# A change to a kernel

A Trainium2 kernel in raw Bass for eight cores. Each change is traced through the code before it is run; then its result is given, and at the end why.

## The inputs

From the reference program:

~~~python
kernel_name = 'mk_prb_d1_jaxref_2048_850e49'
def setup_inputs(seed: int = 0):
    np.random.seed(seed)
    _w = jnp.asarray
    def _L0_attn_setup():
        import jax, jax.numpy as jnp
        import numpy as np
        EMBED_DIM = 2048
        NUM_HEADS = 16
        HEAD_DIM = EMBED_DIM // NUM_HEADS
        KV_C = 512
        Q_C = 1536
        B, S = (2, 2048)
        SCALE = 1.0 / np.sqrt(HEAD_DIM)
        key = jax.random.key(seed)
        ks = jax.random.split(key, 6)
        init = lambda k, shape: jax.random.normal(k, shape, dtype=jnp.float32) / np.sqrt(shape[1])
        return {'x': jax.random.normal(ks[0], (B, S, EMBED_DIM), dtype=jnp.float32), 'w_dq': init(ks[1], (Q_C, EMBED_DIM)), 'w_uq': init(ks[2], (NUM_HEADS * HEAD_DIM, Q_C)), 'w_dkv': init(ks[3], (KV_C, EMBED_DIM)), 'w_ukv': init(ks[4], (2 * NUM_HEADS * HEAD_DIM, KV_C)), 'w_out': init(ks[5], (EMBED_DIM, EMBED_DIM))}
    _L0_attn_in = _L0_attn_setup()
    def _L0_ffn_setup():
        import jax, jax.numpy as jnp
        import numpy as np
        EPS = 1e-05
        def _weight_quant(w):
            scale = jnp.clip(jnp.mean(jnp.abs(w)), EPS, None)
            wq = jnp.clip(jnp.round(w / scale), -1.0, 1.0) * scale
            return w + jax.lax.stop_gradient(wq - w)
        def _act_quant(x):
            scale = 127.0 / jnp.clip(jnp.max(jnp.abs(x), axis=-1, keepdims=True), EPS, None)
            xq = jnp.clip(jnp.round(x * scale), -128.0, 127.0) / scale
            return x + jax.lax.stop_gradient(xq - x)
        def _bitlinear(x, w):
            return jnp.einsum('...i,oi->...o', _act_quant(x), _weight_quant(w))
        key = jax.random.key(seed)
        k1, k2, k3, k4 = jax.random.split(key, 4)
        d_model, d_ffn = (2048, 8192)
        B, S = (4, 2048)
        x = jax.random.normal(k1, (B, S, d_model), dtype=jnp.float32)
        w_gate = jax.random.normal(k2, (d_ffn, d_model), dtype=jnp.float32) * d_model ** (-0.5)
        w_up = jax.random.normal(k3, (d_ffn, d_model), dtype=jnp.float32) * d_model ** (-0.5)
        w_down = jax.random.normal(k4, (d_model, d_ffn), dtype=jnp.float32) * d_ffn ** (-0.5)
        return {'x': x, 'w_gate': w_gate, 'w_up': w_up, 'w_down': w_down}
    _L0_ffn_in = _L0_ffn_setup()
    _d = {
        "L0_attn_x": _L0_attn_in["x"],
        "L0_attn_w_dq": _L0_attn_in["w_dq"],
        "L0_attn_w_uq": _L0_attn_in["w_uq"],
        "L0_attn_w_dkv": _L0_attn_in["w_dkv"],
        "L0_attn_w_ukv": _L0_attn_in["w_ukv"],
        "L0_attn_w_out": _L0_attn_in["w_out"],
        "L0_ffn_w_gate": _L0_ffn_in["w_gate"],
        "L0_ffn_w_up": _L0_ffn_in["w_up"],
        "L0_ffn_w_down": _L0_ffn_in["w_down"],
    }
    _x0 = _d["L0_attn_x"]
    _d["L0_attn_x"] = jax.random.normal(jax.random.fold_in(jax.random.key(seed), 1), (2, 4096, 2048), dtype=_x0.dtype)
    del _x0
    return _d
~~~

## The kernel

This version passes the check below. Parts that the changes do not touch are left out, as marked.

~~~python
import math
import contextlib
import numpy as np
import ml_dtypes
import concourse.bass as bass
import concourse.mybir as mybir
from concourse.bass_utils import run_bass_kernel_spmd
F32 = mybir.dt.float32
BF16 = mybir.dt.bfloat16
F16 = mybir.dt.float16
I32 = mybir.dt.int32
I16 = mybir.dt.int16
AF = mybir.ActivationFunctionType
ALU = mybir.AluOpType
AX = mybir.AxisListType.X
NCORES = 8
D = 2048
FD = 16
QCD = 12
KVCD = 4
HN = 16
FF = 8192
FH = FF // 128
NK = 4608
# ... lines 25 to 39 stand in the diff
    xo_d = nc.dram_tensor("xo", [NQ, D], F32, kind="ExternalInput").ap()
    wdq_d = nc.dram_tensor("wdqT", [D, 1536], F32, kind="ExternalInput").ap()
    wuq_d = nc.dram_tensor("wuqT", [1536, D], F32, kind="ExternalInput").ap()
    wdkv_d = nc.dram_tensor("wdkvT", [D, 512], F32, kind="ExternalInput").ap()
    wukv_d = nc.dram_tensor("wukvT", [512, 2 * D], F32, kind="ExternalInput").ap()
    wo_d = nc.dram_tensor("wot", [FD, 128, D], F32, kind="ExternalInput").ap()
    wg_d = nc.dram_tensor("wgt", [FH, 128, D], F32, kind="ExternalInput").ap()
# ... lines 47 to 56 stand in the diff
    xqs_d = nc.dram_tensor("xqs", [FD, 128, NQ], BF16).ap()
    def at(name, shape, dt, kb):
# ... lines 59 to 65 stand in the diff
            ("sums_c", [128, 48], F32), ("sumsq_c", [128, 48], F32), ("lnt0", [128, 48], F32),
            ("lnt1", [128, 48], F32), ("lnt2", [128, 48], F32), ("scq", [128, 8], F32),
            ("xnmax", [128, 8], F32), ("acc3", [128, 4], F32), ("thr", [128, 16], F32),
# ... lines 69 to 77 left out
    scq, xnmax, acc3, thr = small["scq"], small["xnmax"], small["acc3"], small["thr"]
    sgs, hmax, dscl, hlow = small["sgs"], small["hmax"], small["dscl"], small["hlow"]
    vec, identf, auxs, cpool = small["vec"], small["identf"], small["auxs"], small["cpool"]
    onesf, cids = small["onesf"], small["cids"]
# ... lines 82 to 84 left out
    ckv = at("ckv", [128, KVCD, NK], BF16, 8)
    wukv = at("wukv", [128, KVCD, 2 * D], BF16, 44)
    qfm = at("qfm", [128, HN, NQ], BF16, 76)
    otall = at("otall", [128, HN, NQ], BF16, 108)
# ... lines 89 to 94 left out
    xts = (xt0, xt1)
# ... lines 96 to 99 left out
    qu_h = at("qu_h", [128, D], F16, 172)
    qu_g = at("qu_g", [128, D], F32, 180)
# ... lines 102 to 112 stand in the diff
    sgrow = at("sgrow", [128, NQ], F32, 72)
    gs = at("gs", [128, 2, NQ], F32, 76)
# ... lines 115 to 144 stand in the diff
    def sem(name):
        return stack.enter_context(nc.semaphore(name))
    bar = sem("bar")
    c_in, c_set = sem("c_in"), sem("c_set")
    x_in = (sem("x_in0"), sem("x_in1"))
    w_in = (sem("w_in0"), sem("w_in1"))
    p_in = (sem("p_in0"), sem("p_in1"))
    p_v, p_s = sem("p_v"), sem("p_s")
    wdkv_c = sem("wdkv_c")
    ln_sq, ln_sum, ln_v, ln_var = sem("ln_sq"), sem("ln_sum"), sem("ln_v"), sem("ln_var")
    ln_ln, ln_rstd, ln_nb, xn_rdy = sem("ln_ln"), sem("ln_rstd"), sem("ln_nb"), sem("xn_rdy")
    tp_mm, tp_ev = sem("tp_mm"), sem("tp_ev")
    dkv_mm, dkv_ev = sem("dkv_mm"), sem("dkv_ev")
    xq_m, xq_sc, xq_u, xq_h, xq_v = sem("xq_m"), sem("xq_sc"), sem("xq_u"), sem("xq_h"), sem("xq_v")
# ... lines 159 to 166 stand in the diff
                                               sem("sg_mm"), sem("sg_row"))
    gw_in, uw_in = (sem("gw_in0"), sem("gw_in1")), (sem("uw_in0"), sem("uw_in1"))
    gt_s, ut_s, tg_v, tu_v = sem("gt_s"), sem("ut_s"), sem("tg_v"), sem("tu_v")
# ... lines 170 to 173 left out
    hx_t, hx_v, dg_v, row_mm, row_v = sem("hx_t"), sem("hx_v"), sem("dg_v"), sem("row_mm"), sem("row_v")
# ... lines 175 to 177 left out
    xo_in, ao_in = (sem("xo_in0"), sem("xo_in1")), (sem("ao_in0"), sem("ao_in1"))
    y_o = tuple(sem("y_o%d" % i) for i in range(4))
    def barrier(e, k):
# ... lines 181 to 188 stand in the diff
        return hqi[0][:, n, :] if n < 48 else hqi[1][:, n - 48, :]
# ... lines 190 to 200 stand in the diff
            if h2 == 1:
                e.wait_ge(wdkv_c, 1)
# ... lines 203 to 213 left out
        for n in range(8):
            cc, h2 = divmod(n, 2)
# ... lines 216 to 220 left out
        for n in range(QCD + FD):
            src, nch, col = (wdq_d, FD, n) if n < QCD else (wuq_d, QCD, n - QCD)
            if n >= 2:
                e.wait_ge(wst_c, n - 1)
# ... lines 225 to 240 stand in the diff
                e.wait_ge(hs_o[n], 256)
                e.wait_ge(hm_v, 2 * FH)
# ... lines 243 to 278 left out
        for oc in range(4, FD):
# ... lines 280 to 284 left out
    def pool_prog(e):
# ... lines 286 to 307 left out
        for k in range(32):
            if k >= 2:
                e.wait_ge(p_s, 20 + k - 1)
# ... lines 311 to 321 stand in the diff
            e.wait_ge(h_v, n + 1)
            e.dma_start(out=hs_d[n], in_=hst[:, n % 4, :]).then_inc(hs_o[n % 4], 16)
        for oc in range(FD):
# ... lines 325 to 329 left out
        for oc in range(FD):
# ... lines 331 to 334 left out
    def act_prog(e):
        def ln_tile(it, own):
# ... lines 337 to 353 left out
            a = e.activation(out=xntb[:, it % 2, :], in_=buf[:], func=AF.Identity, scale=lnt1[:, c], bias=lnt2[:, c])
            if own:
# ... lines 356 to 362 stand in the diff
        for it in range(NQT):
            ln_tile(NKC + it, True)
            e.wait_ge(xq_sc, it + 1)
            e.activation(out=qu_u[:], in_=xnof[:, it % 2, :], func=AF.Identity, scale=scq[:, it:it + 1],
                         bias=F16B).then_inc(xq_u, 1)
# ... lines 368 to 372 left out
        for qc in range(QCD):
            e.wait_ge(p_in[0], 16 * (26 + qc + 1))
            e.activation(out=pd0[:], in_=pd0[:], func=AF.Abs, accum_out=acc_col(44 + qc)).then_inc(p_s, 1)
# ... lines 376 to 396 stand in the diff
                e.activation(out=twi[:, st % 3, 0, :], in_=gst[:, st % 2, :], func=AF.Identity, scale=thr[:, 0:1]
                             ).then_inc(gt_s, 1)
                e.wait_ge(uw_in[st % 2], 16 * (st // 2 + 1))
# ... lines 400 to 420 left out
        for m in range(16, FH):
            if m >= 22:
# ... lines 423 to 434 stand in the diff
        def ln_small(it):
            c = slice(it, it + 1)
# ... lines 437 to 448 left out
        def abs_sum(buf, slot, ready, k):
            e.wait_ge(p_in[slot], ready)
            e.reduce_sum(out=acc_col(k), in_=buf[:], axis=AX, apply_absolute_value=True).then_inc(p_v, 1)
# ... lines 452 to 496 left out
        for n in range(QCD + FD):
# ... lines 498 to 503 left out
            for half in range(2):
                e.wait_ge(qp_mm, 2 * n + half + 1)
                dst = qcfm[:, n, half * 512:(half + 1) * 512] if n < QCD else \
# ... lines 507 to 523 stand in the diff
            e.tensor_scalar(out=thr[:, 6:7], in0=auxs[:, 8:9], scalar1=1.0 / 127.0, scalar2=None, op0=ALU.mult
                            ).then_inc(sc_v, 1)
            e.tensor_scalar(out=thr[:, 8:9], in0=auxs[:, 9:10], scalar1=1.0 / 127.0, scalar2=None, op0=ALU.mult
# ... lines 527 to 532 left out
            e.tensor_scalar(out=sgs[:], in0=xnmax[:], scalar1=thr[:, 6:7], scalar2=None, op0=ALU.mult
                            ).then_inc(sc_v, 1)
            e.wait_ge(sc_v, 11)
            e.reciprocal(out=hlow[:], in_=hlow[:]).then_inc(sc_v, 1)
# ... lines 537 to 603 stand in the diff
                    e.tensor_copy(out=hmx[:], in_=hst[:, 0, :]).then_inc(hm_v, 1)
                    e.tensor_copy(out=hmn[:], in_=hst[:, 0, :]).then_inc(hm_v, 1)
# ... lines 606 to 610 left out
        e.scalar_tensor_tensor(out=hmx[:], in0=hmn[:], scalar=-1.0, in1=hmx[:], op0=ALU.mult, op1=ALU.max
                               ).then_inc(hm_v, 1)
        def ao_evac(oc):
# ... lines 614 to 620 stand in the diff
                e.wait_ge(ao_o[0], 128)
                e.wait_ge(ao_o[1], 128)
            e.tensor_tensor(out=hqint(n), in0=hst[:, n % 4, :], in1=qrow[:], op=ALU.mult).then_inc(hq_v, 1)
# ... lines 624 to 626 left out
        def clip2(m):
# ... lines 628 to 634 stand in the diff
        e.tensor_scalar(out=vec[:, 1, :], in0=vec[:, 0, :], scalar1=1.0 / 127.0, scalar2=None, op0=ALU.mult
                        ).then_inc(hx_v, 1)
        e.tensor_tensor(out=vec[:, 3, :], in0=vec[:, 0, :], in1=xnmax[:], op=ALU.mult).then_inc(hx_v, 1)
        e.wait_ge(hx_v, 4)
        e.reciprocal(out=vec[:, 2, :], in_=vec[:, 1, :]).then_inc(hx_v, 1)
# ... lines 640 to 642 left out
        for t in range(8):
            e.tensor_scalar(out=dgh[:, t, :], in0=identf[:], scalar1=vec[:, 2, t:t + 1], scalar2=None,
                            op0=ALU.mult).then_inc(dg_v, 1)
        for t in range(8):
            e.tensor_scalar(out=dgd[:, t, :], in0=identf[:], scalar1=vec[:, 3, t:t + 1], scalar2=None,
# ... lines 648 to 655 stand in the diff
                ao_evac(oc)
# ... lines 657 to 683 left out
        for oc in range(4):
# ... lines 685 to 693 left out
        for oc in range(4, FD):
# ... lines 695 to 698 left out
    def pe_prog(e):
        def transposes(src, base):
            for fc in range(FD):
                if base + fc >= 4:
# ... lines 703 to 709 stand in the diff
            e.wait_ge(xn_rdy, it + 1)
            transposes(xntb[:, it % 2, :], 16 * it)
            if sl == 3:
                e.wait_ge(tp_ev, 16 * (it + 1))
                for cc in range(KVCD):
                    if gi >= 1:
                        e.wait_ge(dkv_ev, 4 * (gi - 1) + cc + 1)
                    for fc in range(FD):
                        mm = e.matmul(out=banks[cc], lhsT=wdkv[:, fc, cc * 128:(cc + 1) * 128],
# ... lines 719 to 729 left out
        for n in range(QCD + FD):
# ... lines 731 to 734 left out
            for half in range(2):
# ... lines 736 to 738 left out
                src = xnofm if n < QCD else qcfm
                for fc in range(nch):
                    mm = e.matmul(out=banks[i % 4], lhsT=wst_b[:, n % 2, fc, :],
# ... lines 742 to 834 stand in the diff
                                      rhs=xqfm[:, fc, half * 512:(half + 1) * 512],
                                      start=(fc == 0), stop=(fc == FD - 1))
                mm.then_inc((g_mm, u_mm)[gu], 1)
        def out_proj(oc):
            e.wait_ge(wo_in[oc % 6], 16 * (oc // 6 + 1))
            if oc >= 2:
# ... lines 841 to 847 stand in the diff
        e.wait_ge(h_v, FH - 1)
# ... lines 849 to 863 stand in the diff
            out_proj(oc)
        e.wait_ge(ao_v, FD)
        e.wait_ge(row_v, 2)
        for b in range(16):
            e.wait_ge(dq_v, b + 1)
            for hc in range(4 * b, 4 * b + 4):
                e.wait_ge(hq_s, hc + 1)
                for o in range(4):
                    for half in range(2):
                        mm = e.matmul(out=banks[2 * o + half], lhsT=td1[:, b % 2, hc % 4, o, :],
                                      rhs=hq(hc)[:, half * 512:(half + 1) * 512], start=(hc == 0), stop=(hc == FH - 1))
            mm.then_inc(d1_mm, 1)
        for oc in range(4, FD):
# ... lines 877 to 900 left out
            pool_prog(nc.gpsimd)
# ... lines 902 to 913 stand in the diff
def kernel(L0_attn_x, L0_attn_w_dq, L0_attn_w_uq, L0_attn_w_dkv, L0_attn_w_ukv,
# ... lines 915 to 929 left out
    wdt = np.ascontiguousarray(np.concatenate([wd1, wd2], axis=0))
# ... lines 931 to 952 stand in the diff
~~~

## The check

Each version is built for the chip and then run in the instruction-level simulator with its race detector on. The run must end, and the outputs must be finite and agree with the reference within bounds. A version can fail by a data race, a semaphore race, a deadlock, NaN or inf, wrong values, a read of memory that it has not written, or a refusal by the build. The simulator fills memory that was never written with NaN and refuses most reads of bytes that still belong to an earlier tile.

## Change 1, to the kernel above

~~~diff
--- before.py
+++ after.py
@@ -25,15 +25,26 @@
 NKC = 36
 NQ = 1024
 NQT = 8
-HPG = 2
-NGRP = HN // HPG
 SCALE = 1.0 / math.sqrt(128.0)
 F16B = 1536.0
 EPS = 1e-5
 EXPB = -5.0
+MASKED = -30000.0
 KB = 1024
 SB0 = 16512
 NW = float(D) * FF
+TILES = [0, 4, 1, 5, 2, 6, 3, 7] + list(range(8, NKC))
+def fills_of(h):
+    ks = [("k", h + 1, kt) for kt in range(9)] if h + 1 < HN else []
+    p = h // 2 + 1
+    vs = [("v", p, 9 * (h % 2) + i) for i in range(9)] if 2 * p < HN else []
+    return [f for pair in zip(ks, vs) for f in pair] if vs else ks
+FIRST_FILLS = [f for i in range(9) for f in (("k", 0, i), ("v", 0, 2 * i), ("v", 0, 2 * i + 1))]
+FILL_BASE = [len(FIRST_FILLS)]
+for _h in range(HN):
+    FILL_BASE.append(FILL_BASE[-1] + len(fills_of(_h)))
+FILL_NO = {f: i + 1 for i, f in enumerate(FIRST_FILLS + [f for h in range(HN) for f in fills_of(h)])}
+NFILL = FILL_BASE[-1]
 def build_nc():
     nc = bass.Bass("TRN2", target_bir_lowering=False)
     xk_d = nc.dram_tensor("xk", [NK, D], F32, kind="ExternalInput").ap()
@@ -47,10 +58,10 @@
     wu_d = nc.dram_tensor("wut", [FH, 128, D], F32, kind="ExternalInput").ap()
     wd_d = nc.dram_tensor("wdt", [FH, 128, D], F32, kind="ExternalInput").ap()
     xot_d = nc.dram_tensor("xot", [FD, 128, NQ], F32, kind="ExternalInput").ap()
-    masks_d = nc.dram_tensor("masks", [512, 512], BF16, kind="ExternalInput").ap()
+    masks_d = nc.dram_tensor("masks", [128, 128], BF16, kind="ExternalInput").ap()
     ones_d = nc.dram_tensor("onesc", [128, 128], BF16, kind="ExternalInput").ap()
     ident_d = nc.dram_tensor("identc", [128, 128], BF16, kind="ExternalInput").ap()
-    cid_d = nc.dram_tensor("cidc", [1, 4], I32, kind="ExternalInput").ap()
+    cid_d = nc.dram_tensor("cidc", [1, 8], I32, kind="ExternalInput").ap()
     y_d = nc.dram_tensor("y", [D, NQ], F32, kind="ExternalOutput").ap()
     hs_d = nc.dram_tensor("hs", [FH, 128, NQ], F32).ap()
     aos_d = nc.dram_tensor("aos", [FD, 128, NQ], BF16).ap()
@@ -59,7 +70,8 @@
         return nc.alloc_sbuf_tensor_at(name, shape, dt, offset=SB0 + int(kb * KB))
     identb = at("identb", [128, 128], BF16, 0)
     onesb = at("onesb", [128, 128], BF16, 0.25)
-    masksb = at("masksb", [128, 4, 512], BF16, 0.5)
+    masksb = at("masksb", [128, 128], BF16, 206)
+    qcur = at("qcur", [128, 2, NQ], BF16, 0.5)
     small = {}
     off = 4.5 * KB
     for name, shape, dt in (
@@ -102,11 +114,12 @@
     wst_f = at("wst_f", [128, 2, D], F32, 148)
     wst_b = at("wst_b", [128, 2, FD, 128], BF16, 164)
     qcfm = at("qcfm", [128, QCD, NQ], BF16, 172)
-    kg = at("kg", [128, HPG, NK], BF16, 140)
-    vg = at("vg", [128, NKC, HPG * 128], BF16, 158)
-    ptile = at("ptile", [128, 2, HPG, 512], BF16, 176)
-    recip_s = at("recip_s", [128, 1024], F32, 180)
-    rep_s = at("rep_s", [128, 2, 512], F32, 184)
+    kg = at("kg", [128, 2, NK], BF16, 140)
+    vg = at("vg", [128, 2, NKC, 256], BF16, 158)
+    ptile = at("ptile", [128, 4, 512], BF16, 194)
+    xth = at("xth", [128, 2, 1024], F32, 198)
+    lns = (at("lns0", [128, NQ], F32, 132), at("lns1", [128, NQ], F32, 76))
+    raws = (at("raws0", [128, NQ], F32, 136), at("raws1", [128, NQ], F32, 80))
     xqfm = at("xqfm", [128, FD, NQ], BF16, 8)
     gst = at("gst", [128, 2, D], F32, 40)
     ust = at("ust", [128, 2, D], F32, 56)
@@ -115,30 +128,30 @@
     hmx = at("hmx", [128, NQ], F32, 84)
     hmn = at("hmn", [128, NQ], F32, 100)
     dgh = at("dgh", [128, 8, 128], F32, 88)
-    dga = at("dga", [128, 8, 128], F32, 188)
-    wob = at("wob", [128, 6, FD, 128], BF16, 140)
-    tw = at("tw", [128, 3, 2, FD, 128], BF16, 164)
-    twi = at("twi", [128, 3, 2, FD * 128], I16, 164)
-    hst = at("hst", [128, 4, NQ], F32, 188)
+    dga = at("dga", [128, 8, 128], F32, 84)
+    wob = at("wob", [128, 6, FD, 128], BF16, 182)
+    tw = at("tw", [128, 3, 2, FD, 128], BF16, 158)
+    twi = at("twi", [128, 3, 2, FD * 128], I16, 158)
+    hst = at("hst", [128, 4, NQ], F32, 140)
     drow = at("drow", [128, NQ], F32, 0.5)
     qrow = at("qrow", [128, NQ], F32, 104)
     hqs = (at("hqa", [128, 48, NQ], BF16, 8), at("hqb", [128, 16, NQ], BF16, 108))
     hqi = (at("hqai", [128, 48, NQ], I16, 8), at("hqbi", [128, 16, NQ], I16, 108))
     dgd = at("dgd", [128, 8, 128], F32, 92)
     aob = at("aob", [128, 2, NQ], BF16, 96)
-    td1 = at("td1", [128, 2, 4, 4, 128], BF16, 164)
-    td1i = at("td1i", [128, 2, D], I16, 164)
-    dst = at("dst", [128, 2, D], F32, 172)
-    td2 = at("td2", [128, 6, 16, 128], BF16, 140)
-    td2i = at("td2i", [128, 6, D], I16, 140)
-    xos = at("xos", [128, 2, NQ], F32, 164)
+    td1 = at("td1", [128, 2, 4, 4, 128], BF16, 158)
+    td1i = at("td1i", [128, 2, D], I16, 158)
+    dst = at("dst", [128, 2, D], F32, 166)
+    td2 = at("td2", [128, 6, 16, 128], BF16, 182)
+    td2i = at("td2i", [128, 6, D], I16, 182)
+    xos = at("xos", [128, 2, NQ], F32, 158)
     aoi = at("aoi", [128, 2, NQ], BF16, 104)
     pas = (at("pa0", [128, D], F32, 76), at("pa1", [128, D], F32, 84))
     wdst = at("wdst", [128, FD, 256], F32, 92)
     pc0 = at("pc0", [128, D], F32, 180)
     pd0 = at("pd0", [128, D], F32, 196)
     pes = (at("pe0", [128, D], F32, 108), at("pe1", [128, D], F32, 116))
-    accTw = at("accTw", [128, 3, 64], F32, 204)
+    accTw = at("accTw", [128, 3, 128], F32, 206.25)
     pp = tuple(nc.alloc_psum_tensor("pp%d" % i, [128, 1024], F32) for i in range(4))
     banks = tuple(pp[i // 2][:, 512 * (i % 2):512 * (i % 2) + 512] for i in range(8))
     stack = contextlib.ExitStack()
@@ -159,8 +172,8 @@
     wukv_c, xqs_o = sem("wukv_c"), (sem("xqs_o0"), sem("xqs_o1"))
     wst_c, qp_mm, qp_ev = sem("wst_c"), sem("qp_mm"), sem("qp_ev")
     kv_mm, kv_ev = sem("kv_mm"), sem("kv_ev")
-    sc_mm, ex_s, mk_v, pv_mm = sem("sc_mm"), sem("ex_s"), sem("mk_v"), sem("pv_mm")
-    rc_v, rep_mm, rep_v, fin_v = sem("rc_v"), sem("rep_mm"), sem("rep_v"), sem("fin_v")
+    sc_mm, ex_s, pv_mm = sem("sc_mm"), sem("ex_s"), sem("pv_mm")
+    raw_v, ln_s, rc_s, fin_v, t0_v, qc_v = sem("raw_v"), sem("ln_s"), sem("rc_s"), sem("fin_v"), sem("t0_v"), sem("qc_v")
     op_mm, ao_v, ao_o = sem("op_mm"), sem("ao_v"), (sem("ao_o0"), sem("ao_o1"))
     wo_in = tuple(sem("wo_in%d" % i) for i in range(6))
     xqf_in, sc_v, sc_t, sg_v, sg_mm, sg_row = (sem("xqf_in"), sem("sc_v"), sem("sc_t"), sem("sg_v"),
@@ -181,8 +194,8 @@
         e.drain().then_inc(bar, 1)
         e.wait_ge(bar, 5 * k)
     scale_blocks = [w[k] for w in (wg_d, wu_d, wd_d) for k in range(FH)]
-    def acc_col(k):
-        return accTw[:, k // 64, k % 64:k % 64 + 1]
+    def acc_col(k, half=0):
+        return accTw[:, k // 64, 2 * (k % 64) + half:2 * (k % 64) + half + 1]
     def hq(n):
         return hqs[0][:, n, :] if n < 48 else hqs[1][:, n - 48, :]
     def hqint(n):
@@ -190,11 +203,10 @@
     TP_OWN = 16 * NKC
     TP_XQ = 16 * (NKC + NQT)
     def sync_prog(e):
-        for p in range(4):
-            e.dma_start(out=masksb[:, p, :], in_=masks_d[p * 128:(p + 1) * 128, :]).then_inc(c_in, 16)
+        e.dma_start(out=masksb[:], in_=masks_d).then_inc(c_in, 16)
         e.dma_start(out=onesb[:], in_=ones_d).then_inc(c_in, 16)
         e.dma_start(out=identb[:], in_=ident_d).then_inc(c_in, 16)
-        e.dma_start(out=cids[0:1, 0:4], in_=cid_d).then_inc(c_in, 16)
+        e.dma_start(out=cids[0:1, 0:8], in_=cid_d).then_inc(c_in, 16)
         for it in range(2):
             e.dma_start(out=xts[it][:], in_=xk_d[it * 128:(it + 1) * 128, :]).then_inc(x_in[it], 16)
         for h2 in range(2):
@@ -225,16 +237,18 @@
             e.dma_start(out=wst_f[:, n % 2, 0:nch * 128].rearrange("p (f c) -> p f c", c=128),
                         in_=src[0:nch * 128, col * 128:col * 128 + 128].rearrange("(f p) c -> p f c", p=128)
                         ).then_inc(w_in[n % 2], 16)
-        e.wait_ge(kv_ev, 54 * NGRP)
+        e.wait_ge(kv_ev, NFILL)
         e.dma_start(out=xqfm[:], in_=xqs_d.rearrange("f p c -> p f c")).then_inc(xqf_in, 16)
-        for n in range(2):
-            e.dma_start(out=gst[:, n, :], in_=wg_d[n]).then_inc(gw_in[n], 16)
-            e.dma_start(out=ust[:, n, :], in_=wu_d[n]).then_inc(uw_in[n], 16)
-        barrier(e, 4)
-        for n in range(2, FH):
-            e.wait_ge(gt_s, n - 1)
+        for n in range(FH):
+            if n in (2, 3):
+                e.wait_ge(t0_v, 2 * n - 3)
+            elif n >= 4:
+                e.wait_ge(gt_s, n - 3)
             e.dma_start(out=gst[:, n % 2, :], in_=wg_d[n]).then_inc(gw_in[n % 2], 16)
-            e.wait_ge(ut_s, n - 1)
+            if n in (2, 3):
+                e.wait_ge(t0_v, 2 * n - 2)
+            elif n >= 4:
+                e.wait_ge(ut_s, n - 3)
             e.dma_start(out=ust[:, n % 2, :], in_=wu_d[n]).then_inc(uw_in[n % 2], 16)
         def load_h(n):
             if n < 4:
@@ -311,11 +325,13 @@
             e.dma_start(out=pes[k % 2][:], in_=scale_blocks[56 + k]).then_inc(p_in[k % 2], 16)
         e.wait_ge(p_s, 52)
         e.wait_ge(qp_ev, 2 * (QCD + FD))
-        for k in range(104):
+        for k in range(208):
             if k >= 2:
                 e.wait_ge(p_v, NKC + k - 1)
-            e.dma_start(out=xts[k % 2][:], in_=scale_blocks[88 + k]).then_inc(p_in[k % 2], 16)
-        barrier(e, 4)
+            e.dma_start(out=xth[:, k % 2, :], in_=scale_blocks[88 + k // 2][:, 1024 * (k % 2):1024 * (k % 2) + 1024]
+                        ).then_inc(p_in[k % 2], 16)
+        e.wait_ge(p_v, NKC + 208)
+        e.wait_ge(pv_mm, NKC * HN)
         for oc in range(6):
             e.dma_start(out=wob[:, oc, :, :].rearrange("p f c -> p (f c)"), in_=wo_d[oc]).then_inc(wo_in[oc], 16)
         for n in range(FH):
@@ -356,7 +372,7 @@
                 a = e.activation(out=xnof[:, it % 2, :], in_=buf[:], func=AF.Identity, scale=lnt1[:, c],
                                  bias=lnt2[:, c])
             a.then_inc(xn_rdy, 1)
-        e.wait_ge(c_set, 5)
+        e.wait_ge(c_set, 6)
         for it in range(NKC):
             ln_tile(it, False)
         barrier(e, 1)
@@ -376,21 +392,31 @@
         for k in range(32):
             e.wait_ge(p_in[k % 2], 16 * ((38 if k % 2 == 0 else 18) + k // 2 + 1))
             e.activation(out=pes[k % 2][:], in_=pes[k % 2][:], func=AF.Abs, accum_out=acc_col(56 + k)).then_inc(p_s, 1)
-        cid = e.alloc_register("cid_s")
-        e.reg_load(cid, cids[0:1, 0:1])
-        for g in range(NGRP):
-            for c in range(NCORES):
-                with e.If_eq(cid, c):
-                    for j in range(NKC):
-                        e.wait_ge(sc_mm, NKC * g + j + 1)
-                        if j >= 2:
-                            e.wait_ge(pv_mm, NKC * g + j - 1)
-                        e.activation(out=ptile[:, j % 2, :, :].rearrange("p h c -> p (h c)"),
-                                     in_=pp[1 + j % 2][:], func=AF.Exp, scale=SCALE,
-                                     bias=EXPB).then_inc(ex_s, 1)
-        barrier(e, 4)
+        def log_sums(h):
+            e.wait_ge(pv_mm, NKC * (h + 1))
+            if h >= 1:
+                e.wait_ge(fin_v, h)
+            e.activation(out=lns[h >= 4][:], in_=pp[1][:], func=AF.Ln).then_inc(ln_s, 1)
+        def inv_sums(h):
+            e.wait_ge(ln_s, h + 1)
+            e.activation(out=lns[h >= 4][:], in_=lns[h >= 4][:], func=AF.Exp, scale=-1.0).then_inc(rc_s, 1)
+        for h in range(HN):
+            for t in range(NKC):
+                n = NKC * h + t
+                q0 = 128 * (TILES[t] % 4) if TILES[t] < 8 else 0
+                e.wait_ge(sc_mm, n + 1)
+                if n >= 4:
+                    e.wait_ge(pv_mm, n - 3)
+                e.activation(out=ptile[:, n % 4, q0:512], in_=banks[4 + n % 3][:, q0:512], func=AF.Exp, scale=SCALE,
+                             bias=EXPB).then_inc(ex_s, 1)
+                if h >= 1 and t == 1:
+                    log_sums(h - 1)
+                if h >= 1 and t == 5:
+                    inv_sums(h - 1)
+        log_sums(HN - 1)
+        inv_sums(HN - 1)
         for st in range(FH + 2):
-            if st < FH:
+            if 2 <= st < FH:
                 if st >= 3:
                     e.wait_ge(u_mm, st - 2)
                 e.wait_ge(gw_in[st % 2], 16 * (st // 2 + 1))
@@ -423,12 +449,13 @@
                 e.wait_ge(d2_mm, m - 21)
             tern_wd(m, td2i[:, (m - 16) % 6, :])
     def dve_prog(e):
-        e.wait_ge(c_in, 16 * 7)
+        e.wait_ge(c_in, 16 * 4)
         e.memset(cpool[:, 0:1], EPS).then_inc(c_set, 1)
         e.memset(cpool[:, 1:2], EXPB).then_inc(c_set, 1)
         e.memset(cpool[:, 2:3], F16B).then_inc(c_set, 1)
         e.memset(onesf[:], 1.0).then_inc(c_set, 1)
         e.tensor_copy(out=identf[:], in_=identb[:]).then_inc(c_set, 1)
+        e.memset(accTw[:], 0.0).then_inc(c_set, 1)
         for h2 in range(2):
             e.wait_ge(w_in[h2], 16)
             e.tensor_copy(out=wdkv[:, :, h2 * 256:(h2 + 1) * 256], in_=wdst[:]).then_inc(wdkv_c, 1)
@@ -507,17 +534,49 @@
                     qfm[:, n - QCD, half * 512:(half + 1) * 512]
                 e.tensor_copy(out=dst, in_=banks[(2 * n + half) % 4]).then_inc(qp_ev, 1)
         e.wait_ge(p_s, 52)
-        cid = e.alloc_register("cid_v")
-        e.reg_load(cid, cids[0:1, 0:1])
-        pk = 0
+        def abs_half(k):
+            e.wait_ge(p_in[k % 2], 16 * ((54 if k % 2 == 0 else 34) + k // 2 + 1))
+            e.reduce_sum(out=acc_col(88 + k // 2, k % 2), in_=xth[:, k % 2, :], axis=AX,
+                         apply_absolute_value=True).then_inc(p_v, 1)
+        def fill_evac(f, bank):
+            kind, i, j = f
+            e.wait_ge(kv_mm, FILL_NO[f])
+            if kind == "k":
+                e.tensor_copy(out=kg[:, i % 2, j * 512:(j + 1) * 512], in_=bank).then_inc(kv_ev, 1)
+            else:
+                e.tensor_copy(out=vg[:, i % 2, 2 * j:2 * j + 2, :].rearrange("p j c -> p (j c)"), in_=bank
+                              ).then_inc(kv_ev, 1)
+        def q_copy(h):
+            if h >= 2:
+                e.wait_ge(sc_mm, NKC * (h - 1))
+            e.tensor_copy(out=qcur[:, h % 2, :], in_=qfm[:, h, :]).then_inc(qc_v, 1)
+        def raw_copy(h):
+            e.wait_ge(pv_mm, NKC * (h + 1))
+            if h >= 1:
+                e.wait_ge(fin_v, h)
+            e.tensor_copy(out=raws[h >= 4][:], in_=pp[0][:]).then_inc(raw_v, 1)
+        def normalise(h):
+            e.wait_ge(raw_v, h + 1)
+            e.wait_ge(rc_s, h + 1)
+            e.tensor_tensor(out=otall[:, h, :], in0=raws[h >= 4][:], in1=lns[h >= 4][:], op=ALU.mult
+                            ).then_inc(fin_v, 1)
+        def tern_first(n, gu):
+            e.wait_ge((gw_in, uw_in)[gu][n], 16)
+            e.wait_ge(pv_mm, NKC * 14)
+            e.tensor_scalar(out=twi[:, n, gu, :], in0=(gst, ust)[gu][:, n, :], scalar1=thr[:, gu:gu + 1],
+                            scalar2=None, op0=ALU.mult).then_inc(t0_v, 1)
+            e.wait_ge(t0_v, 2 * n + gu + 1)
+            e.tensor_scalar(out=tw[:, n, gu, :, :].rearrange("p f c -> p (f c)"), in0=twi[:, n, gu, :],
+                            scalar1=-1.0, scalar2=1.0, op0=ALU.max, op1=ALU.min).then_inc((tg_v, tu_v)[gu], 1)
         def weight_scales():
-            e.wait_ge(p_v, NKC + 104)
+            e.wait_ge(p_v, NKC + 208)
             for mi in range(3):
                 e.reduce_sum(out=acc3[:, mi:mi + 1], in_=accTw[:, mi, :], axis=AX).then_inc(sc_v, 1)
             e.wait_ge(sc_t, 1)
-            e.tensor_copy(out=auxs[0:1, 4:7], in_=pp[0][0:1, 0:3]).then_inc(sc_v, 1)
+            e.tensor_copy(out=auxs[0:1, 4:7], in_=banks[7][0:1, 0:3]).then_inc(sc_v, 1)
+        def weight_rows():
             e.wait_ge(sc_t, 2)
-            e.tensor_scalar(out=auxs[:, 8:11], in0=pp[0][:, 512:515], scalar1=1.0 / NW, scalar2=EPS,
+            e.tensor_scalar(out=auxs[:, 8:11], in0=banks[7][:, 0:3], scalar1=1.0 / NW, scalar2=EPS,
                             op0=ALU.mult, op1=ALU.max).then_inc(sc_v, 1)
             e.wait_ge(sc_v, 5)
             e.reciprocal(out=thr[:, 0:3], in_=auxs[:, 8:11]).then_inc(sc_v, 1)
@@ -537,67 +596,59 @@
             for t in range(8):
                 e.tensor_scalar(out=dga[:, t, :], in0=identf[:], scalar1=sgs[:, t:t + 1], scalar2=None,
                                 op0=ALU.mult).then_inc(sg_v, 1)
-            e.wait_ge(sg_mm, 1)
-            e.tensor_copy(out=sgrow[:], in_=pp[2][:]).then_inc(sg_row, 1)
-        for g in range(NGRP):
-            h0 = g * HPG
-            for i in range(54):
-                e.wait_ge(kv_mm, 54 * g + i + 1)
-                if i < 18:
-                    kt, hh = divmod(i, 2)
-                    e.tensor_copy(out=kg[:, hh, kt * 512:(kt + 1) * 512], in_=banks[2 + i % 4]).then_inc(kv_ev, 1)
-                else:
-                    jj = i - 18
-                    e.tensor_copy(out=vg[:, jj, :], in_=banks[2 + jj % 4][:, 0:HPG * 128]).then_inc(kv_ev, 1)
-                if (i + 1) % 4 == 0 and i + 1 <= 52:
-                    abs_sum(xts[pk % 2], pk % 2, 16 * ((54 if pk % 2 == 0 else 34) + pk // 2 + 1), 88 + pk)
+            for half in range(2):
+                e.wait_ge(sg_mm, half + 1)
+                e.tensor_copy(out=sgrow[:, half * 512:(half + 1) * 512], in_=banks[7]).then_inc(sg_row, 1)
+        e.wait_ge(qp_ev, 2 * (QCD + FD))
+        q_copy(0)
+        for i, f in enumerate(FIRST_FILLS):
+            fill_evac(f, banks[4 + i % 4])
+        pk = 0
+        for h in range(HN):
+            fl = fills_of(h)
+            if h >= 1:
+                raw_copy(h - 1)
+            for i, f in enumerate(fl):
+                fill_evac(f, banks[7])
+                if i == 2 and h >= 1:
+                    normalise(h - 1)
+                if i == 4:
+                    q_copy(h + 1)
+                if 2 <= i <= 16 and pk < 208:
+                    abs_half(pk)
                     pk += 1
-            if g == NGRP - 1:
+            if not fl:
                 weight_scales()
-            for c in range(NCORES):
-                with e.If_eq(cid, c):
-                    n_a = 4 * (c + 1)
-                    for half in range(2):
-                        last = n_a - 1 if half == 0 else NKC - 1
-                        for mp in range(4):
-                            j = last - 3 + mp
-                            e.wait_ge(ex_s, NKC * g + j + 1)
-                            for hh in range(HPG):
-                                m = e.tensor_tensor(out=ptile[:, j % 2, hh, :], in0=ptile[:, j % 2, hh, :],
-                                                    in1=masksb[:, mp, :], op=ALU.mult)
-                            m.then_inc(mk_v, 1)
-                        e.wait_ge(pv_mm, NKC * g + last + 1)
-                        e.reciprocal(out=recip_s[0:64, 0:512], in_=banks[6][0:64, :])
-                        e.reciprocal(out=recip_s[0:64, 512:1024], in_=banks[7][0:64, :]).then_inc(rc_v, 1)
-                        for hh in range(HPG):
-                            n = 4 * g + 2 * half + hh + 1
-                            e.wait_ge(rep_mm, n)
-                            e.tensor_copy(out=rep_s[:, hh, :], in_=banks[7]).then_inc(rep_v, 1)
-                            e.wait_ge(rep_v, n)
-                            e.tensor_tensor(out=otall[:, h0 + hh, half * 512:(half + 1) * 512], in0=banks[hh],
-                                            in1=rep_s[:, hh, :], op=ALU.mult).then_inc(fin_v, 1)
-        barrier(e, 4)
+                normalise(h - 1)
+                weight_rows()
+                for n in range(2):
+                    tern_first(n, 0)
+                    tern_first(n, 1)
+        raw_copy(HN - 1)
+        normalise(HN - 1)
         for st in range(FH + 2):
-            if st < FH:
-                e.wait_ge(gt_s, st + 1)
+            if 2 <= st < FH:
+                e.wait_ge(gt_s, st - 1)
                 e.tensor_scalar(out=tw[:, st % 3, 0, :, :].rearrange("p f c -> p (f c)"), in0=twi[:, st % 3, 0, :],
                                 scalar1=-1.0, scalar2=1.0, op0=ALU.max, op1=ALU.min).then_inc(tg_v, 1)
-                e.wait_ge(ut_s, st + 1)
+                e.wait_ge(ut_s, st - 1)
                 e.tensor_scalar(out=tw[:, st % 3, 1, :, :].rearrange("p f c -> p (f c)"), in0=twi[:, st % 3, 1, :],
                                 scalar1=-1.0, scalar2=1.0, op0=ALU.max, op1=ALU.min).then_inc(tu_v, 1)
             if st >= 2:
                 n = st - 2
                 e.wait_ge(g_mm, n + 1)
+                if n == 0:
+                    e.wait_ge(fin_v, HN)
                 if n >= 2:
                     e.wait_ge(h_v, n - 1)
-                e.tensor_tensor(out=gs[:, n % 2, :], in0=pp[2 * (n % 2)][:], in1=sgrow[:], op=ALU.mult
+                e.tensor_tensor(out=gs[:, n % 2, :], in0=pp[2 * ((n + 1) % 2)][:], in1=sgrow[:], op=ALU.mult
                                 ).then_inc(gs_v, 1)
                 e.wait_ge(si_s, n + 1)
                 e.wait_ge(u_mm, n + 1)
                 if n >= 4:
                     e.wait_ge(hs_o[n % 4], 16 * (n // 4))
                     e.wait_ge(hm_v, 2 * (n - 3))
-                e.tensor_tensor(out=hst[:, n % 4, :], in0=pp[2 * (n % 2) + 1][:], in1=gs[:, n % 2, :], op=ALU.mult
+                e.tensor_tensor(out=hst[:, n % 4, :], in0=pp[2 * ((n + 1) % 2) + 1][:], in1=gs[:, n % 2, :], op=ALU.mult
                                 ).then_inc(h_v, 1)
                 e.wait_ge(h_v, n + 1)
                 if n == 0:
@@ -614,7 +665,7 @@
             e.wait_ge(op_mm, 2 * oc + 2)
             if oc >= 2:
                 e.wait_ge(ao_o[oc % 2], 16 * (oc // 2))
-            e.tensor_copy(out=aob[:, oc % 2, :], in_=pp[oc % 2][:]).then_inc(ao_v, 1)
+            e.tensor_copy(out=aob[:, oc % 2, :], in_=pp[2 + oc % 2][:]).then_inc(ao_v, 1)
         def hq_round(n):
             e.wait_ge(hb_in[n % 4], 16 * (n // 4 + 1))
             if n == 44:
@@ -628,7 +679,7 @@
             sl = (m - 16) % 6
             clip_wd(m, td2[:, sl, :, :].rearrange("p f c -> p (f c)"), td2i[:, sl, :])
         e.wait_ge(hx_t, 1)
-        e.reduce_max(out=vec[:, 0, :], in_=pp[2].ap().rearrange("p (t c) -> p t c", c=128), axis=AX).then_inc(hx_v, 1)
+        e.reduce_max(out=vec[:, 0, :], in_=pp[0].ap().rearrange("p (t c) -> p t c", c=128), axis=AX).then_inc(hx_v, 1)
         e.wait_ge(hx_v, 1)
         e.tensor_tensor(out=vec[:, 0, :], in0=vec[:, 0, :], in1=hlow[:], op=ALU.max).then_inc(hx_v, 1)
         e.wait_ge(hx_v, 2)
@@ -648,8 +699,8 @@
                             op0=ALU.mult).then_inc(dg_v, 1)
         ao_evac(0)
         e.wait_ge(row_mm, 1)
-        e.tensor_copy(out=qrow[:], in_=pp[2][:]).then_inc(row_v, 1)
-        e.tensor_copy(out=drow[:], in_=pp[3][:]).then_inc(row_v, 1)
+        e.tensor_copy(out=qrow[:], in_=pp[0][:]).then_inc(row_v, 1)
+        e.tensor_copy(out=drow[:], in_=pp[1][:]).then_inc(row_v, 1)
         e.wait_ge(row_v, 2)
         for oc in range(FD):
             if oc >= 1:
@@ -703,7 +754,7 @@
                     e.wait_ge(tp_ev, base + fc - 3)
                 e.matmul(out=banks[4 + fc % 4][:, 0:128], lhsT=src[:, fc * 128:(fc + 1) * 128], rhs=identb[:],
                          start=True, stop=True).then_inc(tp_mm, 1)
-        e.wait_ge(c_in, 16 * 7)
+        e.wait_ge(c_in, 16 * 4)
         e.wait_ge(wdkv_c, 2)
         for it in range(NKC):
             gi, sl = divmod(it, 4)
@@ -742,93 +793,117 @@
                                   rhs=src[:, fc, half * 512:(half + 1) * 512],
                                   start=(fc == 0), stop=(fc == nch - 1))
                 mm.then_inc(qp_mm, 1)
-        cid = e.alloc_register("cid_t")
-        e.reg_load(cid, cids[0:1, 0:1])
+        qsel = []
+        for i in range(3):
+            r = e.alloc_register("qsel%d" % i)
+            e.reg_load(r, cids[0:1, i:i + 1])
+            qsel.append(e.snap(r, donate=True, min_val=0, max_val=512))
         e.wait_ge(qp_ev, 2 * (QCD + FD))
-        for g in range(NGRP):
-            h0 = g * HPG
-            if g >= 1:
-                e.wait_ge(ex_s, NKC * g)
-            for i in range(54):
-                if i >= 4:
-                    e.wait_ge(kv_ev, 54 * g + (i - 3 if i < 18 or i >= 20 else i - 1))
-                if i < 18:
-                    kt, hh = divmod(i, 2)
-                    for cc in range(KVCD):
-                        mm = e.matmul(out=banks[2 + i % 4], lhsT=wukv[:, cc, (h0 + hh) * 128:(h0 + hh + 1) * 128],
-                                      rhs=ckv[:, cc, kt * 512:(kt + 1) * 512],
-                                      start=(cc == 0), stop=(cc == KVCD - 1))
+        def fill_mm(f, bank, lo, hi):
+            kind, i, j = f
+            for u in range(lo, hi):
+                if kind == "k":
+                    mm = e.matmul(out=bank, lhsT=wukv[:, u, i * 128:(i + 1) * 128],
+                                  rhs=ckv[:, u, j * 512:(j + 1) * 512], start=(u == 0), stop=(u == 3))
                 else:
-                    jj = i - 18
-                    for cc in range(KVCD):
-                        mm = e.matmul(out=banks[2 + jj % 4][:, 0:HPG * 128], lhsT=ckv[:, cc, jj * 128:(jj + 1) * 128],
-                                      rhs=wukv[:, cc, D + h0 * 128:D + (h0 + HPG) * 128],
-                                      start=(cc == 0), stop=(cc == KVCD - 1))
+                    for sub in range(2):
+                        cc = 2 * (u % 2) + sub
+                        jj = 2 * j + u // 2
+                        mm = e.matmul(out=bank[:, 256 * (u // 2):256 * (u // 2) + 256],
+                                      lhsT=ckv[:, cc, jj * 128:(jj + 1) * 128],
+                                      rhs=wukv[:, cc, D + i * 256:D + (i + 1) * 256], start=(cc == 0), stop=(cc == 3))
+            if hi == 4:
                 mm.then_inc(kv_mm, 1)
-            e.wait_ge(kv_ev, 54 * (g + 1))
-            if g >= 1:
-                e.wait_ge(fin_v, 4 * g)
-            if g == NGRP - 1:
+        for i, f in enumerate(FIRST_FILLS):
+            if i >= 4:
+                e.wait_ge(kv_ev, i - 3)
+            fill_mm(f, banks[4 + i % 4], 0, 4)
+        def columns(key):
+            if key < 8:
+                return slice(512 * (key // 4) + 128 * (key % 4), 512 * (key // 4) + 512)
+            slot = (key - 8) // 4
+            return slice(0, 512) if slot < 4 else bass.ds(qsel[slot - 4], 512)
+        def score(n):
+            h, t = divmod(n, NKC)
+            key = TILES[t]
+            if n >= 3:
+                e.wait_ge(ex_s, n - 2)
+            e.wait_ge(kv_ev, len(FIRST_FILLS) if h == 0 else FILL_NO["k", h, key // 4])
+            e.wait_ge(qc_v, h + 1)
+            kt = kg[:, h % 2, key * 128:(key + 1) * 128]
+            bank = banks[4 + n % 3]
+            if key < 8:
+                q0 = 128 * (key % 4)
+                e.matmul(out=bank[:, q0:512], lhsT=kt, rhs=qcur[:, h % 2, columns(key)],
+                         start=True, stop=False)
+                e.matmul(out=bank[:, q0:q0 + 128], lhsT=identb[:], rhs=masksb[:], start=False, stop=True
+                         ).then_inc(sc_mm, 1)
+            else:
+                e.matmul(out=bank, lhsT=kt, rhs=qcur[:, h % 2, columns(key)], start=True, stop=True
+                         ).then_inc(sc_mm, 1)
+        def weigh(n):
+            h, t = divmod(n, NKC)
+            key = TILES[t]
+            e.wait_ge(ex_s, n + 1)
+            if h >= 1 and t == 0:
+                e.wait_ge(ln_s, h)
+                e.wait_ge(raw_v, h)
+            if h >= 1:
+                e.wait_ge(kv_ev, FILL_NO["v", h // 2, key // 2])
+            q0 = 128 * (key % 4) if key < 8 else 0
+            cols = columns(key)
+            first, last = t < 2, t >= NKC - 2
+            e.matmul(out=pp[1][:, cols], lhsT=onesb[:], rhs=ptile[:, n % 4, q0:512], start=first, stop=last,
+                     skip_group_check=True)
+            e.matmul(out=pp[0][:, cols], lhsT=vg[:, (h // 2) % 2, key, (h % 2) * 128:(h % 2) * 128 + 128],
+                     rhs=ptile[:, n % 4, q0:512], start=first, stop=last, skip_group_check=True).then_inc(pv_mm, 1)
+        def scale_step(t):
+            if t == 2:
                 e.wait_ge(sc_v, 3)
-                e.matmul(out=pp[0][0:1, 0:3], lhsT=onesf[:, 0:1], rhs=acc3[:, 0:3], start=True, stop=True
+                e.matmul(out=banks[7][0:1, 0:3], lhsT=onesf[:, 0:1], rhs=acc3[:, 0:3], start=True, stop=True
                          ).then_inc(sc_t, 1)
+            elif t == 6:
                 e.wait_ge(sc_v, 4)
-                e.matmul(out=pp[0][:, 512:515], lhsT=onesf[0:1, :], rhs=auxs[0:1, 4:7], start=True, stop=True
+                e.matmul(out=banks[7][:, 0:3], lhsT=onesf[0:1, :], rhs=auxs[0:1, 4:7], start=True, stop=True
                          ).then_inc(sc_t, 1)
-                e.wait_ge(sg_v, 8)
-                for half in range(2):
-                    mm = e.matmul(out=banks[4 + half], lhsT=onesf[:],
-                                  rhs=dga[:, 4 * half:4 * half + 4, :].rearrange("p t c -> p (t c)"),
-                                  start=True, stop=True)
-                mm.then_inc(sg_mm, 1)
-                e.wait_ge(sg_row, 1)
-            for c in range(NCORES):
-                with e.If_eq(cid, c):
-                    n_a = 4 * (c + 1)
-                    def scores(j):
-                        if j >= 2:
-                            e.wait_ge(ex_s, NKC * g + j - 1)
-                        q0 = 0 if j < n_a else 512
-                        for hh in range(HPG):
-                            mm = e.matmul(out=banks[2 + 2 * (j % 2) + hh], lhsT=kg[:, hh, j * 128:(j + 1) * 128],
-                                          rhs=qfm[:, h0 + hh, q0:q0 + 512], start=True, stop=True)
-                        mm.then_inc(sc_mm, 1)
-                    scores(0)
-                    for j in range(NKC):
-                        half = 0 if j < n_a else 1
-                        first, last = (0, n_a - 1) if half == 0 else (n_a, NKC - 1)
-                        if j + 1 < NKC and j + 1 != n_a:
-                            scores(j + 1)
-                        if j > last - 4:
-                            e.wait_ge(mk_v, 8 * g + 4 * half + j - (last - 4))
-                        else:
-                            e.wait_ge(ex_s, NKC * g + j + 1)
-                        if j == n_a:
-                            e.wait_ge(fin_v, 4 * g + 2)
-                        for hh in range(HPG):
-                            e.matmul(out=banks[6 + hh][0:64, :], lhsT=onesb[:, 0:64],
-                                     rhs=ptile[:, j % 2, hh, :], start=(j == first), stop=(j == last))
-                        for hh in range(HPG):
-                            mm = e.matmul(out=banks[hh], lhsT=vg[:, j, hh * 128:(hh + 1) * 128],
-                                          rhs=ptile[:, j % 2, hh, :], start=(j == first), stop=(j == last))
-                        mm.then_inc(pv_mm, 1)
-                        if j == last:
-                            e.wait_ge(rc_v, 2 * g + half + 1)
-                            for hh in range(HPG):
-                                if hh == 1:
-                                    e.wait_ge(fin_v, 4 * g + 2 * half + 1)
-                                e.matmul(out=banks[7], lhsT=onesf[0:1, :], rhs=recip_s[0:1, 512 * hh:512 * hh + 512],
-                                         start=True, stop=True).then_inc(rep_mm, 1)
-                            if j + 1 < NKC:
-                                scores(j + 1)
-        barrier(e, 4)
+            elif t in (14, 18):
+                half = (t - 14) // 4
+                if half == 0:
+                    e.wait_ge(sg_v, 8)
+                else:
+                    e.wait_ge(sg_row, 1)
+                e.matmul(out=banks[7], lhsT=onesf[:],
+                         rhs=dga[:, 4 * half:4 * half + 4, :].rearrange("p t c -> p (t c)"),
+                         start=True, stop=True).then_inc(sg_mm, 1)
+        score(0)
+        score(1)
+        for h in range(HN):
+            fl = fills_of(h)
+            for t in range(NKC):
+                n = NKC * h + t
+                i = t // 2
+                if n + 2 < NKC * HN:
+                    score(n + 2)
+                if t == 0 and fl:
+                    e.wait_ge(kv_ev, FILL_BASE[h])
+                    fill_mm(fl[0], banks[7], 0, 3)
+                if t % 2 == 1 and i < len(fl):
+                    fill_mm(fl[i], banks[7], 3, 4)
+                weigh(n)
+                if t % 2 == 0 and 0 < i < len(fl):
+                    e.wait_ge(kv_ev, FILL_BASE[h] + i)
+                    fill_mm(fl[i], banks[7], 0, 3)
+                if h == HN - 1:
+                    scale_step(t)
         e.wait_ge(xqf_in, 16)
         for n in range(FH):
             for gu in range(2):
                 e.wait_ge((tg_v, tu_v)[gu], n + 1)
                 if n >= 2:
                     e.wait_ge((gs_v, h_v)[gu], n - 1)
-                b0 = 4 * (n % 2) + 2 * gu
+                elif n == 1:
+                    e.wait_ge((raw_v, ln_s)[gu], HN)
+                b0 = 4 * ((n + 1) % 2) + 2 * gu
                 for fc in range(FD):
                     for half in range(2):
                         mm = e.matmul(out=banks[b0 + half], lhsT=tw[:, n % 3, gu, fc, :],
@@ -841,7 +916,7 @@
                 e.wait_ge(ao_v, oc - 1)
             for half in range(2):
                 for ic in range(FD):
-                    mm = e.matmul(out=banks[2 * (oc % 2) + half], lhsT=wob[:, oc % 6, ic, :],
+                    mm = e.matmul(out=banks[4 + 2 * (oc % 2) + half], lhsT=wob[:, oc % 6, ic, :],
                                   rhs=otall[:, ic, half * 512:(half + 1) * 512],
                                   start=(ic == 0), stop=(ic == FD - 1))
                 mm.then_inc(op_mm, 1)
@@ -849,15 +924,15 @@
         out_proj(0)
         e.wait_ge(hm_v, 2 * FH + 1)
         for t in range(8):
-            mm = e.transpose(out=pp[2][:, t * 128:(t + 1) * 128], in_=hmx[:, t * 128:(t + 1) * 128], identity=identf[:])
+            mm = e.transpose(out=pp[0][:, t * 128:(t + 1) * 128], in_=hmx[:, t * 128:(t + 1) * 128], identity=identf[:])
         mm.then_inc(hx_t, 1)
         out_proj(1)
         e.wait_ge(dg_v, 16)
         for half in range(2):
-            e.matmul(out=banks[4 + half], lhsT=onesf[:],
+            e.matmul(out=banks[half], lhsT=onesf[:],
                      rhs=dgh[:, 4 * half:4 * half + 4, :].rearrange("p t c -> p (t c)"), start=True, stop=True)
         for half in range(2):
-            mm = e.matmul(out=banks[6 + half], lhsT=onesf[:],
+            mm = e.matmul(out=banks[2 + half], lhsT=onesf[:],
                           rhs=dgd[:, 4 * half:4 * half + 4, :].rearrange("p t c -> p (t c)"), start=True, stop=True)
         mm.then_inc(row_mm, 1)
         for oc in range(2, FD):
@@ -902,12 +977,11 @@
     stack.close()
     return nc
 _BF = ml_dtypes.bfloat16
+def halves_of(c):
+    pair = ((0, c), (1, 7 - c))
+    return pair if c >= 4 else (pair[1], pair[0])
 def _consts():
-    masks = np.zeros((512, 512), dtype=_BF)
-    for p in range(4):
-        kk = np.arange(128)[:, None]
-        qq = np.arange(512)[None, :]
-        masks[p * 128:(p + 1) * 128, :] = (qq >= kk + p * 128).astype(_BF)
+    masks = np.where(np.arange(128)[None, :] >= np.arange(128)[:, None], 0.0, MASKED).astype(_BF)
     ones = np.ones((128, 128), dtype=_BF)
     ident = np.eye(128, dtype=np.float32).astype(_BF)
     return masks, ones, ident
@@ -931,22 +1005,20 @@
     masks, ones, ident = _consts()
     in_maps = []
     for c in range(NCORES):
-        KA = 512 * (c + 1)
-        KBn = NK - KA
-        xk = np.ascontiguousarray(np.concatenate([x[0, :KA], x[1, :KBn]], axis=0))
-        xo = np.ascontiguousarray(np.concatenate([x[0, KA - 512:KA], x[1, KBn - 512:KBn]], axis=0))
+        (b0, i0), (b1, i1) = halves_of(c)
+        xo = np.concatenate([x[b0, 512 * i0:512 * i0 + 512], x[b1, 512 * i1:512 * i1 + 512]], axis=0)
+        xk = np.concatenate([xo, x[b0, :512 * i0], x[b1, :512 * i1]], axis=0)
         in_maps.append(dict(xk=xk, xo=xo, wdqT=wdqT, wuqT=wuqT, wdkvT=wdkvT,
                             wukvT=wukvT, wot=wot, wgt=wgt, wut=wut, wdt=wdt,
                             xot=np.ascontiguousarray(xo.T).reshape(FD, 128, NQ),
                             masks=masks, onesc=ones, identc=ident,
-                            cidc=np.full((1, 4), c, np.int32)))
+                            cidc=np.array([[0 if i0 > s else 512 for s in (4, 5, 6, 7, 7, 7, 7, 7)]], np.int32)))
     nc = build_nc()
     res = run_bass_kernel_spmd(nc, in_maps, core_ids=list(range(NCORES)))
     out = np.empty((2, 4096, D), dtype=np.float32)
     for c in range(NCORES):
         y = np.asarray(res.results[c]["y"], dtype=np.float32).T
-        KA = 512 * (c + 1)
-        KBn = NK - KA
-        out[0, KA - 512:KA] = y[0:512]
-        out[1, KBn - 512:KBn] = y[512:1024]
+        (b0, i0), (b1, i1) = halves_of(c)
+        out[b0, 512 * i0:512 * i0 + 512] = y[0:512]
+        out[b1, 512 * i1:512 * i1 + 512] = y[512:1024]
     return out
~~~

### Trace

1. Diff in order.
 - Header: `TILES`, `fills_of`, `FILL_BASE`, `FILL_NO`, `NFILL` added; `HPG` and `NGRP` removed.
 - DRAM: masks 128x128; `cidc` has 8 entries.
 - SBUF: `masksb`, `qcur`, `vg`, `ptile`, `xth`, `lns`, `raws`, `dga`, `wob`, `tw`, `hst`, `td1`, `dst`, `td2`, `xos` and `accTw` moved, larger or new.
 - Semaphores: `mk_v`, `rc_v`, `rep_*` leave; `raw_v`, `ln_s`, `rc_s`, `t0_v`, `qc_v` come.
 - Sync and pool: new gates on `gst`/`ust`, 208 half-block loads, `barrier(e, 4)` gone.
 - ACT: one head at a time, Ln then Exp. DVE: fills, raw copies, first ternaries. PE: scores two tiles ahead, fills in bank 7, register column offsets.
 - Tail: PSUM pairs swapped. Host: rows assigned by `halves_of`.

2. Space. KiB ranges: `kg` 140-158, `vg` 158-194, `ptile` 194-198, `xth` 198-206, `masksb` 206-206.25, `accTw` 206.25-207.75. End: 16512 + 212736 = 229248 bytes, below 224 KiB = 229376. The small group and early buffers are partly left out. On the printed lines it ends 128 bytes below that.

3. Start-up. The DMAs on `c_in` are now 1+1+1+1 = 4, and both printed waits say `16 * 4`. `c_set` reaches 6 and ACT waits 6, so the `accTw` memset precedes ACT accumulations. The declaration of `cids` is left out; whether it holds 8 columns is not shown.

4. Host and columns. Either branch gives i0 + i1 = 7 with i0 >= 4. Keys 0-7 are own tiles, then 28 tiles in slots 0-6. Slots 0-3 belong to half 0; slots 4-6 use `qsel`, 0 or 512. 512+512 = 1024 stays inside `pp[0]` and within one bank. `NK` = 1024 + 3584 = 4608. Values agree.

5. Accumulation. Are both banks started over all columns? t=0 is key 0, columns 0:512; t=1 is key 4, columns 512:1024, both start=True. Later tiles add, partial ones included. The Trainium skill says `first_mm` clears a whole bank; each bank has one live group, so nothing is lost. `stop` never reaches one bank, since the last two tiles share slot 6 and so a half; the skill's PSUM page says `last_mm` has no effect, and `skip_group_check=True` is set. The scores' mask matmul adds -30000 times identity on columns q0:q0+128 with start=False after the covering start; the scaled exponent is about -2650, giving 0. The diagonal remains, so the sum is positive and Ln is finite.

6. Score pipeline. `score(n)` uses bank 4+n%3 and waits `ex_s >= n-2`, so exp n-3 has read it. `ptile` slot n%4: exp n waits `pv_mm >= n-3`, so weigh n-4 is done. The last, n=575, needs 572. It holds.

7. Fills. `FIRST_FILLS` is 27; heads 0-13 have 18, head 14 has 9, head 15 none: NFILL = 27+252+9 = 288. Bank 7 fill i starts at t=2i after `kv_ev >= FILL_BASE[h]+i` and ends at t=2i+1. V fill: u=0,1 finish columns 0:256 before u=2 starts 256:512, so the second start harms nothing. `kg[(h+1)%2]` is overwritten only after `kv_mm`, which follows head h-1's scores; matmuls complete in program order per the skill. `vg` pair p overwrites p-2, whose last weigh precedes the fill. The reads wait on `FILL_NO`.

8. Query copy: `q_copy(h+1)` waits `sc_mm >= 36h`, all scores of head h-1. Head 15's copy occurs at head 14, i=4, with 9 fills present. Score t=34 waits `qc_v`, which arrives. No cycle.

9. Head change. Weigh t=0 waits `ln_s >= h` and `raw_v >= h`. ACT issues Ln after exp t=1; its score is already issued before weigh t=0. Ln needs `fin_v >= h-1`, normalise(h-2), done one head earlier. Normalise(h-1) needs `rc_s`, after exp t=5, which needs weigh t=1 only. Fill 3 at t=6 needs only three evacuations, made before normalise. No deadlock. PE is held while `pp[0]` and `pp[1]` are read, so no bank conflict.

10. `lns0`/`raws0` lie in `otall` heads 12-15 and serve heads 0-3; those heads are written much later. `lns1`/`raws1` lie in `qfm` heads 0-3, used from head 4, after their copies. Closed by the order qc_v, PE, pv_mm.

11. Scales. 14 heads x 15 halves (i 2..16) = 210 >= 208. Load k waits `p_v >= 36+k-1`, so half k-2 is reduced. Unused odd columns are zero. `xth` over `pd0` waits `p_s` 52. Head 15: t=2 needs `sc_v` 3, t=6 needs 4, both before normalise(14); t=14 needs `sg_v` 8, t=18 `sg_row` 1, each produced without a later PE step.

12. With barrier 4 gone, who orders `thr` for ACT at st=2? `log_sums(15)` waits `pv_mm` 576; PE reached it after `sg_row >= 1`, which DVE gives after writing `thr`. Closed. Second half of `sgrow` has no direct wait, but later DVE work feeds `tg_v`, PE, then `g_mm`, waited before reading.

13. First ternaries: `twi` slots 0,1 are 158-174, in `vg` slot 0 (158-176), whose pair 6 ends at `pv_mm` 504 = 36*14, the printed wait. Slot 2 (174-182) is written by ACT after 576. `gst` n=2 waits `t0_v` 1, ust 2, n=3 waits 3 and 4, n=4 waits `gt_s` 1: correct. `gst` and `xqfm` over `ckv`/`wukv` follow `kv_ev` 288. `gs` over `lns1` waits `fin_v` 16.

14. FFN banks: n=0 uses 4-7, all exps done, bank 7's last read before `tg_v`. n=1 uses 0-3 after `raw_v`/`ln_s` 16. n=63 uses 0-3, so out_proj(0) in 4-5 needs `h_v` 63, the wait. Transposes in `pp[0]` follow `hm_v` 129; row matmuls wait `dg_v` 16. `wob` 182-206 waits all `pv_mm` and `p_v`. The `tw`, `td1`, `dst`, `td2` shifts keep their mutual overlaps.

15. No fault is met. The riskiest access is the restart of `pp[0]`/`pp[1]` per head, closed by `e.wait_ge(raw_v, h)` and `e.wait_ge(ln_s, h)`. Remaining doubt: `cids` width, early buffers at 206 KiB and the builder's treatment of the register offset. A pass is expected.

Verdict before the run: it passes the check (chance of passing: 78 in 100).

### Result

The version passed the check. It also gave the right result on a Trainium2 chip.

## Why change 1 passed

A near version deadlocked:

~~~text
DeadlockException: Deadlock detected!
simulate(): machine quiescent with 5 timeline(s) still parked — deadlock:
  Core 0: DVE waits for ACT, ACT waits for PE, PE waits for DVE.
  Core 0: DVE is stuck at I-4466 (EventSemaphore, just before kernel.py:561): rc_s (Sem142) is 14 and must be >= 15. ACT I-8342 (Activation, kernel.py:402) would add 1, but comes 4 instructions after I-8338, where ACT is stuck; 1 more instruction would add to it.
[cut]
~~~

From that version to this one:

~~~diff
--- before.py
+++ after.py
@@ -575,4 +575,5 @@
             e.wait_ge(sc_t, 1)
             e.tensor_copy(out=auxs[0:1, 4:7], in_=banks[7][0:1, 0:3]).then_inc(sc_v, 1)
+        def weight_rows():
             e.wait_ge(sc_t, 2)
             e.tensor_scalar(out=auxs[:, 8:11], in0=banks[7][:, 0:3], scalar1=1.0 / NW, scalar2=EPS,
@@ -618,6 +619,7 @@
                     pk += 1
             if not fl:
+                weight_scales()
                 normalise(h - 1)
-                weight_scales()
+                weight_rows()
                 for n in range(2):
                     tern_first(n, 0)
@@ -636,4 +638,6 @@
                 n = st - 2
                 e.wait_ge(g_mm, n + 1)
+                if n == 0:
+                    e.wait_ge(fin_v, HN)
                 if n >= 2:
                     e.wait_ge(h_v, n - 1)
~~~

The easiest place to break is head 15, where DVE, PE and ACT wait on each other. PE's `scale_step` at t=2 does `e.wait_ge(sc_v, 3)`, and only after it does PE reach t=3 and issue `score(n + 2)` for t=5. ACT runs `inv_sums(14)`, which raises `rc_s` to 15, after the exp of t=5, and that exp waits for the t=5 score. `normalise(14)` waits `rc_s` 15.

The passing DVE code calls `weight_scales()` before `normalise(h - 1)`. It gives `sc_v` 3, meets `sc_t` 1, and gives `sc_v` 4. PE then passes t=2 and t=6, ACT reaches `inv_sums(14)`, and `weight_rows()` follows.

The near version had `normalise(h - 1)` first. The message fits: DVE stuck with `rc_s` 14, needing 15; ACT four instructions short of the activation that would add it, waiting for PE; PE waiting for DVE. PE's own line is cut from the message; by the printed code, `sc_v` 3 in `scale_step(2)` is the only wait before the t=5 score that DVE has not yet met. The deciding rule, that an engine does not pass a blocked wait in its own program, comes from the code's order and the message. The added `fin_v` wait on `gs` guards memory that `lns1` also uses and has no part in this cycle.

The trace in hindsight. The forecast was right. Step 11 decided it: `sc_v` 3 and 4 "both before normalise(14)" is the order that opens the cycle, though the cycle through ACT was not followed.

Step 9 is false: "after exp t=5, which needs weigh t=1 only". That exp also waits `sc_mm` for the t=5 score, which PE issues at t=3, after `weigh` of t=2 and, in head 15, after `scale_step(2)`.

Step 5 misstates the mask matmul. Its stationary operand is the identity and its moving operand is `masksb`, so it adds the mask itself: -30000 where the query precedes the key and 0 on and above the diagonal. Adding -30000 times the identity would have masked the diagonal, which step 5 rightly says remains.

Steps 2 and 3 and the closing doubt rested partly on left-out lines: the early buffers and the width of `cids`. The pass and the chip run settle these and the register offset for this build.

To carry over. When work for one engine is interleaved into another's per-tile loop, follow each new wait through the scores PE issues ahead and ACT's program order, in the head where the interleaving differs, and check which call DVE makes first.
